# A change to a kernel

A Trainium2 kernel in raw Bass. Each change is traced through the code before it is run; then its result is given, and at the end why.

## The inputs

From the reference program:

~~~python
kernel_name = 'mk_gnn_ffn_d4_gnn_r64_d198d8'
~~~

The reference program's inputs, by name, type and shape:

~~~text
x: float32 [128, 768]
src: int32 [4224]
dst: int32 [4224]
edge_weight: float32 [4224]
L0_gnn_W1: float32 [768, 6144]
L0_gnn_a_src1: float32 [8, 768]
L0_gnn_a_dst1: float32 [8, 768]
L0_gnn_b1: float32 [6144]
L0_gnn_W2: float32 [6144, 768]
L0_gnn_a_src2: float32 [1, 768]
L0_gnn_a_dst2: float32 [1, 768]
L0_gnn_b2: float32 [768]
L0_ffn_v_w: float32 [768]
L0_ffn_v_b: float32 []
L0_ffn_gate_w: float32 [768, 8]
L0_ffn_gate_b: float32 [8]
L0_ffn_w1: float32 [8, 768, 48]
L0_ffn_b1: float32 [8, 48]
L0_ffn_w2: float32 [8, 48, 768]
L0_ffn_b2: float32 [8, 768]
L0_ffn_out_w: float32 [2, 768]
L0_ffn_out_b: float32 [768]
L0_ffn_bk_scale: float32 [768]
L1_gnn_W: float32 [768, 768]
L1_gnn_b: float32 [768]
L1_ffn_Wg: float32 [768, 4]
L1_ffn_bg: float32 [4]
L1_ffn_Wge: float32 [4, 768, 8]
L1_ffn_bge: float32 [4, 8]
L1_ffn_W1: float32 [32, 768, 48]
L1_ffn_b1: float32 [32, 48]
L1_ffn_W2: float32 [32, 48, 768]
L1_ffn_b2: float32 [32, 768]
L2_gnn_Wd: float32 [768, 24]
L2_gnn_bd: float32 [24]
L2_gnn_Wu: float32 [24, 768]
L2_gnn_bu: float32 [768]
L2_gnn_W1: float32 [768, 256]
L2_gnn_b1: float32 [256]
L2_gnn_W2: float32 [256, 768]
L2_gnn_b2: float32 [768]
L2_ffn_w_in: float32 [64, 768]
L2_ffn_g_in: float32 [768]
L2_ffn_w_out: float32 [768, 32]
L2_ffn_g_out: float32 [32]
L3_gnn_W1: float32 [768, 768]
L3_gnn_b1: float32 [768]
L3_gnn_W2: float32 [768, 768]
L3_gnn_b2: float32 [768]
L3_ffn_wq: float32 [768, 768]
L3_ffn_bq: float32 [768]
L3_ffn_wk: float32 [768, 768]
L3_ffn_bk: float32 [768]
L3_ffn_wv: float32 [768, 768]
L3_ffn_bv: float32 [768]
L3_ffn_wo: float32 [768, 768]
L3_ffn_bo: float32 [768]
L3_ffn_ln1_g: float32 [768]
L3_ffn_ln1_b: float32 [768]
L3_ffn_ln2_g: float32 [768]
L3_ffn_ln2_b: float32 [768]
L3_ffn_fc1_w: float32 [48, 768]
L3_ffn_fc1_b: float32 [48]
L3_ffn_fc2_w: float32 [768, 48]
L3_ffn_fc2_b: float32 [768]
L3_ffn_r_ln_g: float32 [768]
L3_ffn_r_ln_b: float32 [768]
L3_ffn_r_in_w: float32 [512, 768]
L3_ffn_r_in_b: float32 [512]
L3_ffn_r_o1_w: float32 [512, 1024]
L3_ffn_r_o1_b: float32 [512]
L3_ffn_r_o2_w: float32 [256, 512]
L3_ffn_r_o2_b: float32 [256]
L3_ffn_r_o3_w: float32 [4, 256]
L3_ffn_r_o3_b: float32 [4]
L3_ffn_lra_down: float32 [3, 256, 768]
L3_ffn_lra_up: float32 [3, 768, 256]
~~~

## The kernel

This version passes the check below. Parts that the changes do not touch are left out, as marked.

~~~python
import concourse.bass as bass
from concourse import mybir
from contextlib import ExitStack
F32 = mybir.dt.float32
BF16 = mybir.dt.bfloat16
I32 = mybir.dt.int32
ALU = mybir.AluOpType
ACT = mybir.ActivationFunctionType
AX = mybir.AxisListType
P = 128
D = 768
C = D // P
# ... lines 13 to 15 left out
EC = EDGES // P
HEADS1 = 8
WIN = 512
# ... lines 19 to 31 left out
BIT = 32
RHD = 512
AH, AD = 12, 64
MLP = 48
HALVES = ((0, WIN), (WIN, D))
EVEN = D // 2
POSITION = [0, 4, 1, 5, 2, 6, 3, 7, 8, 10, 9, 11]
COLS = {}
# ... lines 40 to 42 left out
    COLS[_name] = (_at, _at + _n)
    _at += _n
NCOLS = _at
ROWS = {}
_at = 0
for _name, _n in (("l0_b1", H0), ("l2_b1", HID2), ("l0_gate", E0 + 1), ("l1_gate", G1N + G1N * E1N),
                  ("g_out", BIT), ("r_o3_b", 4)):
# ... lines 50 to 52 left out
UNITS = [
# ... lines 54 to 59 left out
    [("l2_w1", 0, P, C * HID2), ("l2_w2", 1536, P, 2 * D), ("l2_win", 3072, P, C * 2 * BIT),
# ... lines 61 to 65 left out
    [("r_o1", 0, P, 8 * RHD), ("fc1", 8 * RHD, P, C * MLP)],
# ... lines 67 to 73 left out
(U_L0, U_L1, U_L1W1A, U_L1W1B, U_L1W2A, U_L1W2B, U_L2, U_L3A, U_L3B, U_RIN, U_Q, U_RO1, U_K, U_V,
 U_O, U_DOWN, U_UP) = range(len(UNITS))
def build(nc, a, out):
    ctx = ExitStack()
    with ctx:
# ... lines 79 to 85 left out
        xn = sb("xn", [P, D])
        xT = sb("xT", [P, C, P])
        g1 = sb("g1", [P, D])
# ... lines 89 to 93 left out
        avec = sb("avec", [P, 2 * D])
# ... lines 95 to 97 left out
        cols = sb("cols", [P, NCOLS])
# ... lines 99 to 122 left out
        identb = sb("identb", [P, P], BF16)
        combT = sb("combT", [P, P])
        cells = sb("cells", [P, 128])
        bias1 = sb("bias1", [P, 2])
        zT = sb("zT", [P, P])
# ... lines 128 to 131 left out
        ps = ctx.enter_context(nc.psum_tensor("ps", [P, 8 * WIN], F32))
        def bank(n, w=WIN, off=0, rows_=P):
            return ps[0:rows_, n * WIN + off:n * WIN + off + w]
# ... lines 135 to 140 left out
        ident = shiftm[:, P:2 * P]
# ... lines 142 to 149 left out
        w_in_q = g2[:, 256:448].bitcast(BF16)
        w_out_q = g3[0:BIT, 256:640].bitcast(BF16)
        bits = h2[:, 0:384].bitcast(BF16)
        bitsT = h2[:, 384:768].bitcast(BF16)
        SMALL = 16 * 7
        S = {}
        def s(name):
            if name not in S:
                S[name] = sem(name)
            return S[name]
        for name in ("x_in w1_first0_in w1_first1_in w1_first2_in w1_first3_in w1_first4_in cols_in graph_in small_in avec_in w1_in0 w1_in1 w2_in0 w2_in1 w2_used hprod "
                     "h_rows alpha_ready score_sum negmax exped "
                     "attn_ready attnT_ps attnT_ready agg_ready z_ready z_neg z_exp elu_ready "
                     "dve_step pool_step act_step out_done").split():
            s(name)
        for n in range(SLOTS):
            s(f"slot{n}_in")
        landed, filled = [], [0] * SLOTS
        for u, parts in enumerate(UNITS):
            slot = (FIRST_SLOT + u) % SLOTS
            filled[slot] += 16 * len(parts)
            landed.append((slot, filled[slot]))
        released = [("l0_weights_used", 1), ("rows_ps", 6), ("hid_mm", 3), ("hid_mm", 5), ("w2a_used", 1),
                    ("rows_ps", 8), ("rows_ps", 10), ("early_ps", 3), ("rows_ps", 14)]
        def unit(u, name, rearr=None, **kw):
            slot = landed[u][0]
            for part, c0, parts, n in UNITS[u]:
                if part == name:
                    v = ring[0:parts, slot, c0:c0 + n]
                    return v.rearrange(rearr, **kw) if rearr else v
            raise KeyError(name)
        def wait_unit(eng, u):
            slot, value = landed[u]
            eng.wait_ge(S[f"slot{slot}_in"], value)
        cell_at = {}
        def cell(name, n=1):
            if name not in cell_at:
                cell_at[name] = sum(w for _, w in cell_at.values()), n
            lo, w = cell_at[name]
            assert w == n and lo + n <= 128
            return cells[:, lo:lo + n]
        twice, both_var, both_root = cell("twice"), cell("both_var", 2), cell("both_root", 2)
        fc1w = unit(U_RO1, "fc1", "p (c n) -> p c n", c=C)
        fold_row = tk[0:2].rearrange("p a b -> p (a b)")[:, 0:MLP]
        fold_rows, mlp = att[:, 0, 0:2 * MLP], att[:, 1, :]
        fc2T = h1[:, 0:C * (MLP + 1)]
        lower, upper = slice(0, MLP + 1), slice(64, 64 + MLP + 1)
        woT, wo_mid = h1[:, 512:512 + C * BIT], h1[0:2 * BIT, D:D + EVEN]
        y_two = g1[:, 2 * P:2 * P + 2 * BIT]
# ... lines 199 to 204 stand in the diff
        wuT, up_first = attnT[:].rearrange("p a b -> p (a b)")[:, 0:C * (DOWN + 1)], att[0:DOWN + 1].rearrange("p a b -> p (a b)")
        def col(name, i=None, n=1):
            lo, hi = COLS[name]
            return cols[:, lo:hi] if i is None else cols[:, lo + i:lo + i + n]
        def row(name):
            lo, hi = ROWS[name]
            return rows[:, lo:hi]
        def wait(eng, name, value):
            if value >= 1:
                eng.wait_ge(s(name), value)
# ... lines 215 to 222 left out
        def broadcast_row(src, n):
            return src.rearrange("(o n) -> o n", o=1).broadcast_to([P, n])
        @block.sync
        def _(sp):
            def load_avec(h):
                wait(sp, "alpha_ready", h)
                sp.dma_start(avec[:], a["gat_a"][bass.ds(h, 1), :].broadcast_to([P, 2 * D])).then_inc(S["avec_in"], 16)
# ... lines 230 to 280 left out
        def _(pool):
            def link(ins):
                chained(pool, "pool_step", ins)
            def inverse_root(k, root=rstd[:], of=var[:], half=mhalf):
                pool.wait_ge(s("var_ready"), k)
# ... lines 286 to 294 left out
            pool.tensor_copy(identb[:], ident).then_inc(s("constants"), 1)
# ... lines 296 to 298 left out
            pool.memset(zT[:], 1.0).then_inc(s("constants"), 1)
# ... lines 300 to 308 left out
            def residual_bias(k, bias):
# ... lines 310 to 312 left out
                else:
                    pool.wait_ge(s("adj_scaled"), 1)
# ... lines 315 to 317 left out
            def inverse_degree_root(n):
                pool.wait_ge(s("degree"), n + 1)
                pool.tensor_tensor(cell("deg_root", 2)[:, n:n + 1], cell("degree", 2)[:, n:n + 1], mhalf[:], ALU.pow) \
# ... lines 321 to 333 left out
            pool.tensor_tensor(g3[0:11, :], g2[0:11, :], g1[0:11, :], ALU.mult).then_inc(s("tail_ready"), 1)
# ... lines 335 to 347 left out
            pool.dma_start(g1[0:G1N * E1N, :], a["l1_b2"]).then_inc(s("in_b2"), 16)
# ... lines 349 to 351 left out
            pool.dma_start(g4[0:BIT, :], a["l2_wout"]).then_inc(s("in_wout"), 16)
# ... lines 353 to 359 left out
            load_row(avec[:, 0:D], "l3_b1")
            load_row(avec[:, D:2 * D], "bv")
# ... lines 362 to 365 left out
            pool.tensor_scalar(cell("act_cap"), twice, 127.0 / QUANT_EPS, None, ALU.mult).then_inc(s("cap_ready"), 1)
# ... lines 367 to 371 left out
            pool.dma_start(row0[upper, EVEN:D], a["fc2"][:, EVEN:D]).then_inc(s("in_fc2"), 16)
            inverse_root(10, both_root, both_var, mhalf2[:])
            load_row(avec[:, 0:D], "bo")
            inverse_root(11)
        @block.scalar
        def _(act):
            def copy(dst, src):
                return nc.scalar.activation(dst, src, ACT.Copy)
            def link(ins):
                chained(act, "act_step", ins)
            def part_T(k):
                for n in (0, 2):
                    act.wait_ge(s("T_ps"), 3 * k - 2 + n)
                    copy(xT[:, 2 * n:2 * n + 2, :], bank(4 + n, 2 * P).rearrange("p (c n) -> p c n", n=P)) \
                        .then_inc(s("T_outer_ready"), 1)
            def affine_T(name, dst, vectors, signal):
                for value, chunks in ((1, (0, 1)), (3, (4,))):
                    act.wait_ge(s(name), value)
                    for c in chunks:
                        last = nc.scalar.activation(dst[:, c * P:(c + 1) * P], hat_at(c), ACT.Identity,
                                                    bias=col(vectors + "_b", c), scale=col(vectors + "_g", c))
                    last.then_inc(s(signal + "_outer"), 1)
            def head_rows(h, par):
# ... lines 395 to 398 left out
                copy(h1[:, par * D:(par + 1) * D], head_psum(par)).then_inc(S["h_rows"], 1)
# ... lines 400 to 403 left out
            def head_attnT(h, par):
                wait(act, "attnT_ps", h + 1)
                copy(attnT[:, par, :], bank(7, P, 384)).then_inc(S["attnT_ready"], 1)
# ... lines 407 to 418 left out
            act.dma_start(cols[:], a["cols"]).then_inc(S["cols_in"], 16)
            act.wait_ge(s("constants"), 1)
            nc.scalar.activation(cell("scrap"), mhalf[:], ACT.Exp)
# ... lines 422 to 430 left out
            act.dma_start(bias1[0:DOWN, 0:1], a["bd"]).then_inc(S["small_in"], 16)
            act.dma_start(bias1[0:MLP, 1:2], a["fc1_b"]).then_inc(S["small_in"], 16)
# ... lines 433 to 436 left out
            copy(h1[:, 0:WIN], bank(4)).then_inc(s("gat2_rows"), 1)
# ... lines 438 to 445 left out
            copy(h1[:, H0:2 * H0], ps[:, 4 * WIN:4 * WIN + H0]).then_inc(s("hidT"), 1)
            act.wait_ge(s("l2_ps"), 1)
            copy(wuT, bank(6, C * (DOWN + 1))).then_inc(s("l2_copied"), 1)
            act.wait_ge(s("l2_ps"), 2)
            copy(up_first, bank(1, HID2, 0, DOWN + 1)).then_inc(s("l2_copied"), 1)
# ... lines 451 to 460 left out
            def hidden_T(g):
                act.wait_ge(s("hid_ps"), g + 2)
                copy(h2[:, g * H0:(g + 1) * H0], bank(4 + g % 2, H0)).then_inc(s("hidT"), 1)
# ... lines 464 to 471 left out
            act.wait_ge(s("early_ps"), 1)
            copy(woT, bank(7, C * BIT)).then_inc(s("early_copied"), 1)
            part_T(5)
            act.wait_ge(s("l2_ps"), 3)
            act.wait_ge(s("constants"), 5)
            nc.scalar.activation(zT[0:DOWN, :], bank(7, P, 0, DOWN), ACT.Relu, bias=bias1[0:DOWN, 0:1]) \
                .then_inc(s("l2_copied"), 1)
            act.wait_ge(s("early_ps"), 2)
            for t in range(4):
# ... lines 481 to 486 stand in the diff
            act.wait_ge(s("var_ready"), 6)
            for lo, hi in ((0, D // 2), (D // 2, D)):
                nc.scalar.activation(xn[:, lo:hi], x[:, lo:hi], ACT.Identity, bias=mv[:, 0:1], scale=-1.0) \
# ... lines 490 to 514 stand in the diff
            copy(fc2T, bank(7, C * (MLP + 1))).then_inc(s("mlp_copied"), 1)
            nc.scalar.activation(cell("scrap"), mhalf[:], ACT.Gelu)
            affine_T("zhatT_ps", xT[:].rearrange("p c n -> p (c n)"), "r_ln", "xrT")
            act.wait_ge(s("xb_ready"), 4)
            act.wait_ge(s("mlp_ps"), 4)
            for part in (lower, upper):
                copy(row1[part, 0:EVEN], ps[part, 2 * WIN:2 * WIN + EVEN]).then_inc(s("mlp_copied"), 1)
            affine_T("zhatT_ps", g1, "ln1", "xaT")
            for f in range(4):
                act.wait_ge(s("rin_ps"), f + 1)
# ... lines 525 to 527 left out
            nc.scalar.activation(mean_rows, bank(0), ACT.Copy, scale=1.0 / BIT).then_inc(s("mean_copied"), 1)
# ... lines 529 to 536 left out
            for h in range(AH):
# ... lines 538 to 541 left out
                nc.scalar.activation(h1[:, h * P:(h + 1) * P], score_ps(h), ACT.Exp,
                                     bias=cell("s_negmax", AH)[:, h:h + 1], scale=AD ** -0.5,
                                     accum_out=cell("s_sum", AH)[:, h:h + 1]).then_inc(s("sexp"), 1)
            for g in range(3):
                act.wait_ge(s("pT_ps"), g + 1)
                copy(h2[:, g * 512:(g + 1) * 512], bank((4, 5, 3)[g])).then_inc(s("pT_ready"), 1)
            for n in (0, 2):
                act.wait_ge(s("oT_ps"), n + 1)
                copy(xT[:, 2 * n:2 * n + 2, :], bank(n, 2 * P).rearrange("p (c n) -> p c n", n=P)) \
                    .then_inc(s("o_outer_ready"), 1)
            nc.scalar.activation(cell("scrap"), mhalf[:], ACT.Gelu)
            for n in (0, 2):
                act.wait_ge(s("T_ps"), 22 + n)
                copy(xT[:, 2 * n:2 * n + 2, :], bank((6, 7, 4)[n], 2 * P).rearrange("p (c n) -> p c n", n=P)) \
                    .then_inc(s("T_outer_ready"), 1)
            act.wait_ge(s("mlp_rows"), 1)
            nc.scalar.activation(fold_rows[:, 0:MLP], fold_rows[:, MLP:2 * MLP], ACT.Gelu).then_inc(s("mlp_copied"), 1)
            act.wait_ge(s("mlp_ps"), 6)
            copy(zT[:], bank(5, P, 2 * P)).then_inc(s("mlp_copied"), 1)
            sel = cell("selected", 3)
            act.wait_ge(s("rank_ps"), 2)
            for k, lo, hi in ((1, EVEN, 512), (2, 512, D)):
                nc.scalar.activation(g4[:, lo:hi], even(2, 1)[:, lo - EVEN:hi - EVEN], ACT.Copy, scale=sel[:, k:k + 1]) \
# ... lines 565 to 567 left out
        def _(dve):
            def link(ins):
                chained(dve, "dve_step", ins)
# ... lines 571 to 576 left out
            def whiten(k):
                link(nc.vector.bn_aggr(mv[:], stats[:].rearrange("p a b -> p (a b)")))
                nc.vector.tensor_scalar(var[:], mv[:, 1:2], LN_EPS, None, ALU.add).then_inc(s("var_ready"), 1)
# ... lines 580 to 585 left out
            def centre(k):
                link(nc.vector.bn_aggr(mv[:], stats[:].rearrange("p a b -> p (a b)")))
                nc.vector.tensor_scalar(var[:], mv[:, 1:2], LN_EPS, None, ALU.add).then_inc(s("var_ready"), 1)
                for lo, hi in ((0, D // 2), (D // 2, D)):
                    nc.vector.tensor_scalar(xn[:, lo:hi], x[:, lo:hi], mv[:, 0:1], None, ALU.subtract) \
# ... lines 591 to 594 left out
            def affine_T(name, dst, vectors, signal):
                for value, chunks in ((2, (2, 3)), (4, (5,))):
                    dve.wait_ge(s(name), value)
                    for c in chunks:
# ... lines 599 to 601 left out
            def part_T(k):
                dve.wait_ge(s("T_ps"), 3 * k - 1)
                nc.vector.tensor_copy(xT[:, 2:4, :], bank(5, 2 * P).rearrange("p (c n) -> p c n", n=P)) \
# ... lines 605 to 608 left out
            normalise(1, xn, x, "xn_ready")
# ... lines 610 to 612 left out
            iota_rows = iotab.unsqueeze(1).broadcast_to([P, EC, P])
            part_T(1)
            for n, dst in ((0, oh_dst), (1, oh_src[:, 0])):
                nc.vector.tensor_tensor(dst, iota_rows, idxb[:, n, :].unsqueeze(2).broadcast_to([P, EC, P]),
                                        ALU.is_equal).then_inc(s("onehots"), 1)
            def head_alphas(h, par):
# ... lines 619 to 622 left out
                link(nc.vector.tensor_tensor_reduce(g3[:], hp, avec[:, 0:D], 1.0, 0.0, ALU.mult, ALU.add,
                                                    alpha[:, par, 0:1]))
                nc.vector.tensor_tensor_reduce(g4[:], hp, avec[:, D:2 * D], 1.0, 0.0, ALU.mult, ALU.add,
# ... lines 626 to 643 left out
            def head_z(h):
# ... lines 645 to 647 left out
                nc.vector.tensor_tensor(g1[:].rearrange("p (c n) -> p c n", n=P),
                                        ps[:, 6 * WIN:6 * WIN + D].rearrange("p (c n) -> p c n", n=P),
                                        b1.unsqueeze(2).broadcast_to([P, C, P]), ALU.add).then_inc(S["z_ready"], 1)
                wait(dve, "z_ready", h + 1)
                nc.vector.tensor_scalar(g2[:], g1[:], 0.0, None, ALU.min).then_inc(S["z_neg"], 1)
# ... lines 653 to 689 left out
            def weigh_edges(n):
                for at in range(20 * n, min(20 * n + 20, 3 * EC)):
                    e, k = at // 3, at % 3
                    last_ = nc.vector.tensor_scalar(oh_src[:, 1 + k, e, :], iotab, idxb[:, 1, e:e + 1], ewb[:, k, e:e + 1],
                                                    ALU.is_equal, ALU.mult)
                last_.then_inc(s("ew_rows"), 1)
# ... lines 696 to 724 left out
            def add_residual(k, at, base, worth_each=None):
                for n, (lo, hi) in enumerate(HALVES):
                    dve.wait_ge(s("rows_ps"), 2 * k - 1 + n)
# ... lines 728 to 869 left out
            normalise(3, xn, x, "xn_ready")
# ... lines 871 to 889 left out
            def hidden_bias(g):
                dve.wait_ge(s("hid_mm"), g + 2)
                scaled(h1[:, g * H0:(g + 1) * H0], bank(g, H0), avec[:, g * H0:(g + 1) * H0]).then_inc(s("hid_ready"), 1)
# ... lines 893 to 910 left out
            wabs, worth, winv = cell("w_abs", 2), cell("w_worth", 2), cell("w_inverse", 2)
            nc.vector.tensor_reduce(wabs[:, 0:1], w_in, AX.X, ALU.add, apply_absolute_value=True).then_inc(s("wsum_ready"), 1)
            nc.vector.tensor_reduce(wabs[0:BIT, 1:2], g4[0:BIT, :], AX.X, ALU.add, apply_absolute_value=True) \
                .then_inc(s("wsum_ready"), 1)
            dve.wait_ge(s("wsum_ps"), 1)
            for n, size in enumerate((2 * BIT * D, BIT * D)):
                link(nc.vector.tensor_scalar(worth[:, n:n + 1], bank(7, 1, P + n), 1.0 / size, QUANT_EPS, ALU.mult, ALU.max))
            link(nc.vector.reciprocal(winv, worth))
            link(nc.vector.tensor_scalar(g1[:, 0:384], w_in, winv[:, 0:1], ROUND, ALU.mult, ALU.add))
            link(nc.vector.tensor_scalar(g1[:, 0:384], g1[:, 0:384], ROUND, 1.0, ALU.subtract, ALU.min))
            nc.vector.tensor_scalar(w_in_q, g1[:, 0:384], -1.0, None, ALU.max).then_inc(s("w_quantised"), 1)
            dve.wait_ge(s("w_quantised"), 1)
            link(nc.vector.tensor_scalar(g1[0:BIT, :], g4[0:BIT, :], winv[0:BIT, 1:2], ROUND, ALU.mult, ALU.add))
            link(nc.vector.tensor_scalar(g1[0:BIT, :], g1[0:BIT, :], ROUND, 1.0, ALU.subtract, ALU.min))
            nc.vector.tensor_scalar(w_out_q, g1[0:BIT, :], -1.0, None, ALU.max).then_inc(s("w_quantised"), 1)
            dve.wait_ge(s("w_quantised"), 2)
            w_mean = cell("w_mean")[0:BIT, :]
            link(nc.vector.tensor_reduce(w_mean, w_out_q, AX.X, ALU.add))
            link(nc.vector.tensor_scalar(w_mean, w_mean, 1.0 / D, None, ALU.mult))
            nc.vector.tensor_scalar(g1[0:BIT, :], w_out_q, w_mean, None, ALU.subtract).then_inc(s("w_quantised"), 1)
            dve.wait_ge(s("w_quantised"), 3)
            add_residual(4, 0, x)
            normalise(5, xn, x, "xn_ready")
            part_T(5)
            dve.wait_ge(s("l2_ps"), 4)
            nc.vector.tensor_copy(g2[:, 0:HID2], bank(0, HID2)).then_inc(s("node_rows"), 1)
            dve.wait_ge(s("l2_ps"), 5)
            nc.vector.tensor_scalar(g1[:, 0:HID2], bank(1, HID2), 0.0, None, ALU.max).then_inc(s("node_rows"), 1)
            dve.wait_ge(S["xb_ready"], 3)
            third = D // 3
            for n, at in enumerate(third_at):
# ... lines 942 to 944 left out
                else:
                    dve.wait_ge(s("rows_ps"), 10)
# ... lines 947 to 955 left out
            largest, scale, square = cell("act_max"), cell("act_scale"), cell("square")
            link(nc.vector.bn_aggr(mv[:], thirds[:].rearrange("p a b -> p (a b)")))
            nc.vector.tensor_scalar(var[:], mv[:, 1:2], 1.0 + RMS_EPS, RMS_EPS * LN_EPS, ALU.mult, ALU.add) \
                .then_inc(s("var_ready"), 1)
            dve.wait_ge(s("in_g_in"), 16)
            link(nc.vector.scalar_tensor_tensor(out=g1[:], in0=x[:], scalar=mv[:, 0:1], in1=row0[:], op0=ALU.subtract,
                                                op1=ALU.mult))
            link(nc.vector.tensor_reduce(largest, g1[:], AX.X, ALU.max, apply_absolute_value=True))
            def integers(dst, tmp, n, parts):
                cuts = [(k * n // parts, (k + 1) * n // parts) for k in range(parts)]
                for lo, hi in cuts:
                    nc.vector.tensor_scalar(tmp[:, lo:hi], tmp[:, lo:hi], scale, ROUND, ALU.mult, ALU.add) \
# ... lines 968 to 971 left out
                    nc.vector.tensor_scalar(dst[:, lo:hi], tmp[:, lo:hi], ROUND, 127.0, ALU.subtract, ALU.min) \
                        .then_inc(s("bits_ready"), 1)
            def worth_of(n, root, dst):
                link(nc.vector.tensor_scalar(largest, largest, root, QUANT_EPS, ALU.mult, ALU.max))
                return nc.vector.scalar_tensor_tensor(out=dst, in0=largest, scalar=1.0 / 127.0, in1=worth[:, n:n + 1],
                                                      op0=ALU.mult, op1=ALU.mult)
            link(nc.vector.reciprocal(scale, largest))
            dve.wait_ge(s("cap_ready"), 1)
            link(nc.vector.tensor_scalar(scale, scale, 127.0, cell("act_cap"), ALU.mult, ALU.min))
# ... lines 981 to 990 stand in the diff
            nc.vector.tensor_scalar(var[:], square, 1.0 / BIT, RMS_EPS, ALU.mult, ALU.add).then_inc(s("var_ready"), 1)
            link(nc.vector.tensor_tensor(y_gain, y, row("g_out"), ALU.mult))
            link(nc.vector.tensor_reduce(largest, y_gain, AX.X, ALU.max, apply_absolute_value=True))
            link(nc.vector.tensor_scalar(scale, largest, 1.0 / 127.0, None, ALU.mult))
            link(nc.vector.reciprocal(scale, scale))
            dve.wait_ge(s("rstd_ready"), 7)
            link(nc.vector.scalar_tensor_tensor(out=scale, in0=rstd[:], scalar=127.0 / QUANT_EPS, in1=scale, op0=ALU.mult,
                                                op1=ALU.min))
            integers(bits_y, y_gain, BIT, 1)
            link(worth_of(1, rstd[:], cell("unit_out")))
            dve.wait_ge(s("bits_ready"), 3)
            nc.vector.tensor_scalar(y_two.rearrange("p (a b) -> p a b", b=BIT), bits_y.unsqueeze(1).broadcast_to([P, 2, BIT]),
                                    cell("unit_out"), None, ALU.mult).then_inc(s("bits_ready"), 1)
            dve.wait_ge(s("bits_ps"), 3)
            nc.vector.tensor_copy(bitsT[0:BIT, 0:P], ps[0:BIT, 4 * WIN:4 * WIN + P // 2].bitcast(BF16)) \
                .then_inc(s("bitsT_ready"), 1)
            add_residual(6, 0, x, cell("unit_out"))
# ... lines 1008 to 1014 stand in the diff
            link(nc.vector.bn_aggr(mv[:], stats[:].rearrange("p a b -> p (a b)")))
            nc.vector.tensor_scalar(both_var[:, 1:2], mv[:, 1:2], 1.0 + LN_EPS, LN_EPS * LN_EPS, ALU.mult, ALU.add) \
                .then_inc(s("var_ready"), 1)
            nc.vector.tensor_scalar(both_var[:, 0:1], mv[:, 1:2], LN_EPS, None, ALU.add).then_inc(s("var_ready"), 1)
            dve.wait_ge(s("rstd_ready"), 9)
            for lo, hi in ((0, D // 2), (D // 2, D)):
                nc.vector.tensor_scalar(g1[:, lo:hi], x[:, lo:hi], mv[:, 0:1], both_root[:, 1:2], ALU.subtract, ALU.mult) \
                    .then_inc(s("zhat_ready"), 1)
            affine_T("zhatT_ps", xT[:].rearrange("p c n -> p (c n)"), "r_ln", "xrT")
            affine_T("zhatT_ps", g1, "ln1", "xaT")
            link(nc.vector.tensor_scalar(xn[:], x[:], mv[:, 0:1], both_root[:, 0:1], ALU.subtract, ALU.mult))
            def biased_T(dst, ps_at, bias):
                return nc.vector.tensor_tensor(dst.rearrange("p (c n) -> p c n", n=P),
                                               ps[:, ps_at:ps_at + D].rearrange("p (c n) -> p c n", n=P),
                                               bias.unsqueeze(2).broadcast_to([P, C, P]), ALU.add)
            dve.wait_ge(s("eT_ready"), 4)
            gmean = cell("router_mean", 4)
# ... lines 1032 to 1038 left out
            lg, bit, nbit, sel = cell("router_logits", 4), cell("bits", 2), cell("not_bits", 2), cell("selected", 3)
# ... lines 1040 to 1046 left out
            negmax, total = cell("s_negmax", AH), cell("s_sum", AH)
# ... lines 1048 to 1055 left out
            for g in range(3):
# ... lines 1057 to 1059 left out
                nc.vector.tensor_tensor(v, v, total[:, 4 * g:4 * g + 4].unsqueeze(2).broadcast_to([P, 4, P]), ALU.mult) \
                    .then_inc(s("p_ready"), 1)
            def heads_values(n):
                lo, hi = HALVES[n]
                dve.wait_ge(s("v_ps"), n + 1)
                nc.vector.tensor_tensor(g4[:, lo:hi], ps[:, 6 * WIN + lo:6 * WIN + hi], avec[:, D + lo:D + hi], ALU.add) \
# ... lines 1066 to 1069 left out
            link(nc.vector.scalar_tensor_tensor(out=g3[:], in0=avec[:, 0:D], scalar=bit[:, 0:1], in1=xn[:], op0=ALU.mult,
# ... lines 1071 to 1073 left out
            nc.vector.tensor_copy(xT[:, 2:4, :], bank(1, 2 * P).rearrange("p (c n) -> p c n", n=P)) \
                .then_inc(s("o_inner_ready"), 1)
            for n, (lo, hi) in enumerate(HALVES):
                dve.wait_ge(s("wo_ps"), n + 1)
                nc.vector.scalar_tensor_tensor(out=g1[:, lo:hi], in0=ps[:, 4 * WIN + lo:4 * WIN + hi],
# ... lines 1079 to 1081 left out
                statistics(n, g1)
            link(nc.vector.bn_aggr(mv[:], stats[:].rearrange("p a b -> p (a b)")))
            nc.vector.tensor_scalar(var[:], mv[:, 1:2], LN_EPS, None, ALU.add).then_inc(s("var_ready"), 1)
            dve.wait_ge(s("T_ps"), 23)
            nc.vector.tensor_copy(xT[:, 2:4, :], bank(7, 2 * P).rearrange("p (c n) -> p c n", n=P)) \
                .then_inc(s("T_inner_ready"), 1)
            shift = cell("mean_share")
            dve.wait_ge(s("rstd_ready"), 10)
            link(nc.vector.tensor_scalar(shift, mv[:, 0:1], rstd[:], -1.0, ALU.mult, ALU.mult))
            dve.wait_ge(s("mlp_copied"), 2)
            link(nc.vector.scalar_tensor_tensor(out=fold_rows[:, MLP:2 * MLP], in0=fold_rows[:, 0:MLP], scalar=shift,
                                                in1=fold_rows[:, MLP:2 * MLP], op0=ALU.mult, op1=ALU.add))
            dve.wait_ge(s("mlp_ps"), 5)
            nc.vector.scalar_tensor_tensor(out=fold_rows[:, MLP:2 * MLP], in0=bank(5, MLP), scalar=rstd[:],
                                           in1=fold_rows[:, MLP:2 * MLP], op0=ALU.mult, op1=ALU.add) \
                .then_inc(s("mlp_rows"), 1)
            link(nc.vector.tensor_copy(mlp, bit[:, 1:2].broadcast_to([P, P])))
            dve.wait_ge(s("mlp_copied"), 6)
            nc.vector.tensor_scalar(mlp.rearrange("p (a b) -> p a b", b=64)[:, :, 0:MLP],
                                    fold_rows[:, 0:MLP].unsqueeze(1).broadcast_to([P, 2, MLP]), bit[:, 1:2], None, ALU.mult) \
                .then_inc(s("mlp_rows"), 1)
            link(nc.vector.tensor_tensor(xb[:], x[:], g1[:], ALU.add))
            dve.wait_ge(s("rank_ps"), 1)
            for k, lo, hi in ((0, 0, 256), (1, 256, EVEN)):
                nc.vector.tensor_scalar(g4[:, lo:hi], even(2, 0)[:, lo:hi], sel[:, k:k + 1], None, ALU.mult) \
                    .then_inc(s("rank_lower"), 1)
            part_T(9)
            for n in range(2):
                dve.wait_ge(s("mlp_ps"), 7 + n)
                link(nc.vector.tensor_tensor(xb[:, n * EVEN:(n + 1) * EVEN], even(0, n), xb[:, n * EVEN:(n + 1) * EVEN],
# ... lines 1112 to 1117 left out
        def _(pe):
            mm, tr = nc.tensor.matmul, nc.tensor.transpose
            def stay_warm(n, spare=7):
                some = shiftm[:].bitcast(BF16)
                for _ in range(n):
                    mm(bank(spare), some[:, 0:P], some[:, 0:WIN], start=True, stop=True)
            def warm_until(n, name, value):
                stay_warm(n)
                pe.wait_ge(s(name), value)
            def T_at(c):
                return bank(4 + c // 2, P, c % 2 * P)
            def transpose_rows(src, name, before):
                for c in range(C):
                    if c in before:
                        pe.wait_ge(s(name), before[c])
                    last = tr(T_at(c), src[:, c * P:(c + 1) * P], ident)
                    if c % 2:
                        last.then_inc(s("T_ps"), 1)
            def aggregate(src, adjT, name, before):
                for c in range(C):
# ... lines 1138 to 1140 left out
                    if c % 2:
                        last.then_inc(s("T_ps"), 1)
# ... lines 1143 to 1156 left out
            def turn_fc2():
                pe.wait_ge(s("in_fc2"), 32)
                pe.wait_ge(s("mlp_copied"), 2)
                for c in range(C):
                    last_ = tr(bank(7, MLP + 1, c * (MLP + 1)), row0[lower, c * P:(c + 1) * P],
                               ident[0:MLP + 1, 0:MLP + 1])
                last_.then_inc(s("mlp_ps"), 1)
# ... lines 1164 to 1197 left out
            def turn_attention(h):
                wait(pe, "attn_ready", h + 1)
                wait(pe, "attnT_ready", h)
                tr(bank(7, P, 384), att[:, 1, :], ident).then_inc(S["attnT_ps"], 1)
# ... lines 1202 to 1223 left out
            def turn_adjacency(n, adjT):
                pe.wait_ge(s("adj_half"), n + 1)
                tr(bank(3, P), adjT[:], ident).then_inc(s("adj_ps"), 1)
# ... lines 1227 to 1241 left out
            def count_edges():
                pe.wait_ge(s("onehots"), 2)
                for e in range(EC):
                    last_ = mm(bank(3, P), oh_dst[:, e, :], oh_src[:, 0, e, :], start=(e == 0), stop=(e == EC - 1))
                last_.then_inc(s("counted"), 1)
# ... lines 1247 to 1278 left out
            for lo, hi in HALVES:
                mm(ps[:, lo:hi], attnT[:, 0, :], h1[:, lo:hi], start=True, stop=True).then_inc(s("rows_ps"), 1)
# ... lines 1281 to 1310 left out
            for c in range(3):
                last = tr(ps[:, 4 * WIN + c * P:4 * WIN + (c + 1) * P], h1[:, c * P:(c + 1) * P], ident)
            last.then_inc(s("hid_ps"), 1)
            shift_green(4)
            stay_warm(2, 1)
# ... lines 1316 to 1326 left out
            tr(bank(7, P, 0, 11), comb[:, 0:11], ident).then_inc(s("combT_ps"), 1)
            wait_unit(pe, U_L2)
            w = unit(U_L2, "l2_wu")
            for c in range(C):
                last = tr(bank(6, DOWN + 1, c * (DOWN + 1)), w[:, c * P:(c + 1) * P], ident[0:DOWN + 1, 0:DOWN + 1])
# ... lines 1332 to 1334 left out
            for lo, hi in HALVES:
                mm(ps[:, 2 * WIN + lo:2 * WIN + hi], combT[:], g3[:, lo:hi], start=False, stop=True) \
                    .then_inc(s("rows_ps"), 1)
            pe.wait_ge(s("adj_ready"), 2)
            w = unit(U_L2, "l2_w1", "p (c n) -> p c n", c=C)
            pe.wait_ge(s("l2_copied"), 1)
# ... lines 1341 to 1344 left out
            warm_until(1, "rstd_ready", 3)
            stay_warm(2)
            aggregate(xn, adj1T, "xn_ready", in_halves(3))
            product(3, U_L1, "l1_w", 0, "rows_ps")
            warm_until(5, "var_ready", 4)
            stay_warm(1)
            transpose_rows(xn, "xn_ready", in_halves(4))
            n36 = G1N + G1N * E1N
            for c in range(C):
                wait_T(4, c)
                last = mm(bank(7, n36), xT[:, c, :], gatew1[:, c * n36:(c + 1) * n36], start=(c == 0), stop=(c == C - 1))
            last.then_inc(s("gate_ps"), 1)
            def hidden(g):
# ... lines 1358 to 1361 left out
                for c in range(C):
                    last_ = mm(bank(g, H0), xT[:, c, :], weights[:, c, lo:lo + H0], start=(c == 0), stop=(c == C - 1))
                last_.then_inc(s("hid_mm"), 1)
            def turn_hidden(g):
# ... lines 1366 to 1368 left out
                for c in range(3):
                    last_ = tr(bank(4 + g % 2, P, c * P), h1[:, g * H0 + c * P:g * H0 + (c + 1) * P], ident)
                last_.then_inc(s("hid_ps"), 1)
            def hidden_out(g, halves=HALVES):
# ... lines 1373 to 1376 left out
                for lo, hi in halves:
                    for c in range(3):
                        last_ = mm(ps[:, lo:hi], h2[:, g * H0 + c * P:g * H0 + (c + 1) * P],
                                   weights[:, 3 * (g % 2) + c, lo:hi], start=False, stop=(g == 3 and c == 2))
                return last_
# ... lines 1382 to 1384 left out
            tr(bank(7, P, 0, 32), comb[:, 0:32], ident).then_inc(s("combT_ps"), 1)
# ... lines 1386 to 1391 left out
            for lo, hi in HALVES:
                mm(ps[:, lo:hi], combT[0:32, :], g1[0:32, lo:hi], start=True, stop=False)
# ... lines 1394 to 1397 left out
            mm(bank(7, 1, P), ones[:], cell("w_abs", 2)[:, 0:1], start=True, stop=True)
            mm(bank(7, 1, P + 1), ones[0:BIT, :], cell("w_abs", 2)[0:BIT, 1:2], start=True, stop=True) \
# ... lines 1400 to 1403 left out
            hidden_out(3, HALVES[:1]).then_inc(s("rows_ps"), 1)
            pe.wait_ge(s("w_quantised"), 3)
            for c in range(C):
                last = tr(bank(7, BIT, c * BIT), g1[0:BIT, c * P:(c + 1) * P], ident[0:BIT, 0:BIT])
            last.then_inc(s("early_ps"), 1)
            hidden_out(2, HALVES[1:])
            hidden_out(3, HALVES[1:]).then_inc(s("rows_ps"), 1)
            wait_unit(pe, U_L3A)
            pe.wait_ge(s("early_copied"), 1)
            w = unit(U_L3A, "l3_w1", "p (c n) -> p c n", c=C)
            quarter = D // 4
            for c in range(C):
                for t in range(4):
                    last = mm(ps[t * BIT:(t + 1) * BIT, 3 * WIN:3 * WIN + quarter], woT[:, c * BIT:(c + 1) * BIT],
                              w[:, c, t * quarter:(t + 1) * quarter], start=(c == 0), stop=(c == C - 1),
                              tile_position=(0, t * BIT))
            last.then_inc(s("early_ps"), 1)
            pe.wait_ge(s("residual"), 4)
            mm(bank(1, HID2), ident, row("l2_b1"), start=True, stop=False)
            transpose_rows(xn, "xn_ready", in_halves(5))
            wait_unit(pe, U_L2)
            w = unit(U_L2, "l2_wd", "p (c n) -> p c n", c=C)
            for c in range(C):
                wait_T(5, c)
                last = mm(bank(7, P, 0, DOWN), w[:, c, :], xT[:, c, :], start=(c == 0), stop=(c == C - 1))
            last.then_inc(s("l2_ps"), 1)
            w = unit(U_L2, "l2_w1", "p (c n) -> p c n", c=C)
            for c in range(C):
# ... lines 1432 to 1441 stand in the diff
            last.then_inc(s("l2_ps"), 1)
            stay_warm(2, 4)
            pe.wait_ge(s("l2_copied"), 4)
            w = unit(U_L2, "l2_w2", "p (c n) -> p c n", c=2)
            third = D // 3
            for n, at in enumerate(third_at):
                for c in range(2):
                    last = mm(ps[:, at:at + third], g3[:, c * P:(c + 1) * P], w[:, c, n * third:(n + 1) * third],
                              start=(c == 0), stop=(c == 1))
                if n < 2:
# ... lines 1452 to 1466 stand in the diff
                    if n == 0:
                        wait_T(6, c)
                    last_ = mm(even(2, n), xT[:, c, :], w[:, c, n * EVEN:(n + 1) * EVEN], start=(c == 0), stop=False)
                return last_
            early(0, range(0, 3))
            pe.wait_ge(s("constants"), 2)
# ... lines 1473 to 1485 stand in the diff
            early(1, range(0, 2))
            pe.wait_ge(s("bits_ready"), 3)
# ... lines 1488 to 1515 stand in the diff
                    pe.wait_ge(s("node_rows"), 3)
                if c == 3:
                    pe.wait_ge(s("early_copied"), 8)
                last = mm(T_at(c), xn[:, c * P:(c + 1) * P], adj1T[:], start=True, stop=True)
                if c % 2:
                    last.then_inc(s("T_ps"), 1)
            product(7, U_L3B, "l3_w2", 0, "rows_ps", between=turn_fc2)
            wait_unit(pe, U_DOWN)
            pe.wait_ge(s("mlp_copied"), 3)
            w = unit(U_DOWN, "down", "p (c n) -> p c n", c=C)
            def join_mlp(chunks):
                for c in chunks:
                    for n, part in enumerate((lower, upper)):
                        last_ = mm(ps[part, 2 * WIN:2 * WIN + EVEN], fc2T[:, c * (MLP + 1):(c + 1) * (MLP + 1)],
                                   w[:, c, n * EVEN:(n + 1) * EVEN], start=(c == 0), stop=(c == C - 1),
                                   tile_position=(0, 64 * n))
                return last_
            join_mlp(range(0, 4))
            def product_T(weights, first_bank, outs, operand, signal, emptied=None, ready=None):
                chunks = weights.shape[1]
                for o in range(outs):
# ... lines 1537 to 1541 left out
                    for c in range(chunks):
                        if o == 0 and ready is not None:
                            ready(c)
                        last_ = mm(to, weights[:, c, o * P:(o + 1) * P], operand(c), start=(c == 0), stop=(c == chunks - 1))
                    if emptied is not None or o == outs - 1:
                        last_.then_inc(s(signal), 1)
# ... lines 1548 to 1552 left out
            transpose_hats(g1, "zhat_ready", "zhatT_ps")
            join_mlp(range(4, C)).then_inc(s("mlp_ps"), 1)
            wait_unit(pe, U_RIN)
            product_T(unit(U_RIN, "r_in", "p (c n) -> p c n", c=C), 0, 4, lambda c: xT[:, c, :], "rin_ps", emptied="eT_ready",
# ... lines 1557 to 1560 left out
            pe.wait_ge(s("mlp_copied"), 5)
            product_T(unit(U_Q, "wq", "p (c n) -> p c n", c=C), 2, C, lambda c: g1[:, c * P:(c + 1) * P], "q_ps")
            wait_unit(pe, U_RO1)
            pe.wait_ge(s("gmean_ready"), 1)
            gmean = cell("router_mean", 4)
            w = unit(U_RO1, "r_o1", "p (c n) -> p c n", c=8)
            for t in range(4):
                last = mm(ps[t * BIT:(t + 1) * BIT, 0:RHD], gmean[:, t:t + 1].broadcast_to([P, BIT]), w[:, 4 + t, :],
                          start=True, stop=True, tile_position=(0, t * BIT))
# ... lines 1570 to 1580 left out
            product_T(unit(U_K, "wk", "p (c n) -> p c n", c=C), 4, C, lambda c: g1[:, c * P:(c + 1) * P], "k_ps")
# ... lines 1582 to 1597 left out
            def turn_probabilities(g):
                pe.wait_ge(s("p_ready"), g + 1)
                for h in range(4):
                    last_ = tr(bank((4, 5, 3)[g], P, h * P), h1[:, (4 * g + h) * P:(4 * g + h + 1) * P], ident)
                last_.then_inc(s("pT_ps"), 1)
# ... lines 1603 to 1605 left out
            for lo, hi in HALVES:
                for c in range(C):
                    last = mm(ps[:, 6 * WIN + lo:6 * WIN + hi], g1[:, c * P:(c + 1) * P], w[:, c, lo:hi],
# ... lines 1609 to 1619 left out
            def heads_out(c):
                for half in range(2):
                    at = POSITION[2 * c + half]
                    last_ = mm(out_at(c)[half * AD:(half + 1) * AD],
                               g4[:, c * P + half * AD:c * P + (half + 1) * AD], h2[:, at * P:(at + 1) * P],
                               start=True, stop=True, tile_position=(0, half * AD))
                return last_
# ... lines 1627 to 1645 left out
            for c in range(C):
# ... lines 1647 to 1649 left out
                if c % 2:
                    last.then_inc(s("T_ps"), 1)
            w = unit(U_DOWN, "down", "p (c n) -> p c n", c=C)
            for n in range(2):
                for c in range(C):
                    if n == 0:
                        wait_T(8, c)
                    if n == 0 and c == 4:
                        for k in range(C):
                            last = mm(bank(5, MLP), xT[:, k, :], fc1w[:, k, :], start=(k == 0), stop=(k == C - 1))
                        last.then_inc(s("mlp_ps"), 1)
                    if n == 1 and c == 4:
                        pe.wait_ge(s("mlp_rows"), 2)
                        tr(bank(5, P, 2 * P), mlp, ident).then_inc(s("mlp_ps"), 1)
                    mm(even(2, n), xT[:, c, :], w[:, c, n * EVEN:(n + 1) * EVEN], start=(c == 0), stop=False)
            pe.wait_ge(s("mlp_copied"), 7)
# ... lines 1666 to 1668 left out
            for n, part in enumerate((lower, upper)):
                mm(even(0, n), zT[part, :], row0[part, n * EVEN:(n + 1) * EVEN], start=True, stop=True,
                   tile_position=(64 * n, 0)).then_inc(s("mlp_ps"), 1)
            for c in range(C):
# ... lines 1673 to 1676 left out
                if c % 2:
                    last.then_inc(s("T_ps"), 1)
# ... lines 1679 to 1742 left out
~~~

## The check

Each version is built for the chip and then run in the instruction-level simulator with its race detector on. The run must end, and the outputs must be finite and agree with the reference within bounds. A version can fail by a data race, a semaphore race, a deadlock, NaN or inf, wrong values, a read of memory that it has not written, or a refusal by the build. The simulator fills memory that was never written with NaN and refuses most reads of bytes that still belong to an earlier tile.

## Change 1, to the kernel above

~~~diff
--- before.py
+++ after.py
@@ -199,6 +199,13 @@
         gate, y = g1[:, BIT:2 * BIT], g1[:, 3 * BIT:4 * BIT]
         mean_rows = h2[:, 0:RHD]
         third_at = (0, 2 * WIN, WIN)
+        def node_psum(n):
+            return bank(6 + n, EVEN, 128 * n)
+        def early_T(c):
+            return bank(4 + c // 4, P, c % 4 * P)
+        def bits_T(n, w=D // 4, off=0):
+            return bank(5 - n, w, 256 * (1 - n) + off)
+        bit_ps_at = lambda n, off: bank(5, n, 448 + off)
         def even(at, n):
             return bank(at + n, EVEN)
         adj_scaled = adj2T
@@ -481,6 +488,8 @@
                 last = copy(h1[t // 2 * BIT:(t // 2 + 1) * BIT, D + t % 2 * D // 4:D + (t % 2 + 1) * D // 4],
                             ps[t * BIT:(t + 1) * BIT, 3 * WIN:3 * WIN + D // 4])
             last.then_inc(s("early_copied"), 1)
+            act.wait_ge(s("mlp_ps"), 1)
+            copy(fold_row, bank(7, MLP, 0, 2)).then_inc(s("mlp_copied"), 1)
             act.wait_ge(s("l2_ps"), 6)
             copy(g3[:, 0:HID2], bank(2, HID2)).then_inc(s("l2_copied"), 1)
             nc.scalar.activation(cell("scrap"), mhalf[:], ACT.Silu)
@@ -490,25 +499,24 @@
                     .then_inc(s("early_copied"), 1)
             for n, signal in enumerate(("T_outer_ready", "T_inner_ready", "T_outer_ready")):
                 act.wait_ge(s("T_ps"), 16 + n)
-                nc.scalar.activation(xT[:, 2 * n:2 * n + 2, :], bank(4 + n, 2 * P).rearrange("p (c n) -> p c n", n=P),
+                two = bank(4 + n // 2, 2 * P, n % 2 * 2 * P)
+                nc.scalar.activation(xT[:, 2 * n:2 * n + 2, :], two.rearrange("p (c n) -> p c n", n=P),
                                      ACT.Copy, scale=-1.0).then_inc(s(signal), 1)
-            act.wait_ge(s("mlp_ps"), 1)
-            copy(fold_row, bank(7, MLP, 0, 2)).then_inc(s("mlp_copied"), 1)
             act.wait_ge(s("bits_ps"), 1)
-            copy(bitsT[:, 0:D // 2], bank(4, D // 4).bitcast(BF16)).then_inc(s("bitsT_ready"), 1)
+            copy(bitsT[:, 0:D // 2], bits_T(0).bitcast(BF16)).then_inc(s("bitsT_ready"), 1)
             act.wait_ge(s("bit_ps"), 1)
             act.wait_ge(s("unit_ready"), 1)
-            nc.scalar.activation(gate, bank(6, BIT, BIT), ACT.Silu, scale=cell("unit_in")).then_inc(s("gated"), 1)
+            nc.scalar.activation(gate, bit_ps_at(BIT, BIT), ACT.Silu, scale=cell("unit_in")).then_inc(s("gated"), 1)
             act.wait_ge(s("bits_ps"), 4)
-            copy(zT[0:2 * BIT, :], bank(6, P, 2 * P, 2 * BIT)).then_inc(s("early_copied"), 1)
+            copy(zT[0:2 * BIT, :], bank(5, P, 0, 2 * BIT)).then_inc(s("early_copied"), 1)
             for n in range(2):
                 act.wait_ge(s("early_ps"), 4 + n)
                 copy(g1[:, n * EVEN:(n + 1) * EVEN], even(2, n)).then_inc(s("early_copied"), 1)
             act.wait_ge(s("early_ps"), 7)
-            nc.scalar.activation(xn[:, EVEN:D], even(2, 1), ACT.Relu).then_inc(s("early_copied"), 1)
+            nc.scalar.activation(xn[:, EVEN:D], node_psum(1), ACT.Relu).then_inc(s("early_copied"), 1)
             part_T(7)
             act.wait_ge(s("mlp_ps"), 2)
-            copy(fold_rows, bank(7, 2 * MLP, 2 * P)).then_inc(s("mlp_copied"), 1)
+            copy(fold_rows, bank(7, 2 * MLP)).then_inc(s("mlp_copied"), 1)
             for c in range(C):
                 nc.scalar.activation(fc1w[:, c, :], fc1w[:, c, :], ACT.Copy, scale=col("ln2_g", c))
             act.wait_ge(s("mlp_ps"), 3)
@@ -981,10 +989,10 @@
             integers(bits, g1[:], D, 2)
             worth_of(0, twice, cell("unit_in")).then_inc(s("unit_ready"), 1)
             dve.wait_ge(s("bits_ps"), 2)
-            nc.vector.tensor_copy(bitsT[:, D // 2:D], bank(5, D // 4).bitcast(BF16)).then_inc(s("bitsT_ready"), 1)
+            nc.vector.tensor_copy(bitsT[:, D // 2:D], bits_T(1).bitcast(BF16)).then_inc(s("bitsT_ready"), 1)
             dve.wait_ge(s("unit_ready"), 1)
             dve.wait_ge(s("gated"), 1)
-            link(nc.vector.scalar_tensor_tensor(out=y, in0=bank(6, BIT), scalar=cell("unit_in"), in1=gate, op0=ALU.mult,
+            link(nc.vector.scalar_tensor_tensor(out=y, in0=bit_ps_at(BIT, 0), scalar=cell("unit_in"), in1=gate, op0=ALU.mult,
                                                 op1=ALU.mult))
             bits_y, y_gain = h2[:, 0:BIT // 2].bitcast(BF16), g1[:, 4 * BIT:5 * BIT]
             link(nc.vector.tensor_tensor_reduce(y_gain, y, y, 1.0, 0.0, ALU.mult, ALU.add, square))
@@ -1008,7 +1016,7 @@
             whiten(8)
             nc.vector.tensor_scalar(adj_scaled[:], adj1T[:], rstd[:], None, ALU.mult).then_inc(s("adj_scaled"), 1)
             dve.wait_ge(s("early_ps"), 6)
-            nc.vector.tensor_scalar(xn[:, 0:EVEN], even(2, 0), 0.0, None, ALU.max).then_inc(s("node_rows"), 1)
+            nc.vector.tensor_scalar(xn[:, 0:EVEN], node_psum(0), 0.0, None, ALU.max).then_inc(s("node_rows"), 1)
             part_T(7)
             dve.wait_ge(S["xb_ready"], 4)
             add_residual(7, 0, xb)
@@ -1432,10 +1440,17 @@
                 mm(bank(0, HID2), xT[:, c, :], w[:, c, :], start=(c == 0), stop=False)
             pe.wait_ge(s("l2_copied"), 3)
             mm(bank(0, HID2), zT[0:DOWN + 1, :], up_first, start=False, stop=True).then_inc(s("l2_ps"), 1)
-            stay_warm(2, 4)
+            wait_unit(pe, U_RO1)
+            def fold_mean(chunks):
+                for c in chunks:
+                    lo = COLS["ln2_g"][0] + c
+                    last_ = mm(bank(7, MLP, 0, 2), cols[:, lo:lo + C + 1:C], fc1w[:, c, :], start=(c == 0), stop=(c == C - 1))
+                return last_
+            pe.wait_ge(s("l2_copied"), 3)
+            fold_mean(range(0, 3))
             pe.wait_ge(s("node_rows"), 1)
             mm(bank(1, HID2), adj2T[:], g2[:, 0:HID2], start=False, stop=True).then_inc(s("l2_ps"), 1)
-            stay_warm(2, 4)
+            fold_mean(range(3, C)).then_inc(s("mlp_ps"), 1)
             pe.wait_ge(s("node_rows"), 2)
             for c in range(2):
                 last = mm(bank(2, P, c * P), g1[:, c * P:(c + 1) * P], adj2T[:], start=True, stop=True)
@@ -1452,15 +1467,16 @@
                     last.then_inc(s("l2_ps"), 1)
                 else:
                     last.then_inc(s("rows_ps"), 2)
-            wait_unit(pe, U_RO1)
-            for c in range(C):
-                lo = COLS["ln2_g"][0] + c
-                last = mm(bank(7, MLP, 0, 2), cols[:, lo:lo + C + 1:C], fc1w[:, c, :], start=(c == 0), stop=(c == C - 1))
-            last.then_inc(s("mlp_ps"), 1)
-            stay_warm(4, 6)
-            pe.wait_ge(s("var_ready"), 6)
-            stay_warm(2, 6)
-            transpose_rows(xn, "early_copied", {0: 3, 3: 4})
+            pe.wait_ge(s("in_l3_b1"), 16)
+            pe.wait_ge(s("mlp_copied"), 1)
+            for n in range(2):
+                mm(node_psum(n), ident, avec[:, n * EVEN:(n + 1) * EVEN], start=True, stop=False)
+            for c in range(C):
+                if c % 3 == 0:
+                    pe.wait_ge(s("early_copied"), 3 + c // 3)
+                last = tr(early_T(c), xn[:, c * P:(c + 1) * P], ident)
+                if c % 2:
+                    last.then_inc(s("T_ps"), 1)
             w = unit(U_L3A, "l3_w1", "p (c n) -> p c n", c=C)
             def early(n, chunks):
                 for c in chunks:
@@ -1473,13 +1489,13 @@
             for c in range(C):
                 if c % 3 == 0:
                     pe.wait_ge(s("bits_ready"), 1 + c // 3)
-                last = tr(bank(4 + c // 3, P // 2, c % 3 * P // 2).bitcast(BF16), bits[:, c * P:(c + 1) * P], identb[:])
+                last = tr(bits_T(c // 3, P // 2, c % 3 * P // 2).bitcast(BF16), bits[:, c * P:(c + 1) * P], identb[:])
                 if c % 3 == 2:
                     last.then_inc(s("bits_ps"), 1)
             early(0, range(3, 4))
             pe.wait_ge(s("bitsT_ready"), 2)
             for c in range(C):
-                last = mm(bank(6, 2 * BIT), bitsT[:, c * P:(c + 1) * P], w_in_q[:, c * 2 * BIT:(c + 1) * 2 * BIT],
+                last = mm(bit_ps_at(2 * BIT, 0), bitsT[:, c * P:(c + 1) * P], w_in_q[:, c * 2 * BIT:(c + 1) * 2 * BIT],
                           start=(c == 0), stop=(c == C - 1))
             last.then_inc(s("bit_ps"), 1)
             early(0, range(4, C))
@@ -1488,28 +1504,24 @@
             tr(ps[0:BIT, 4 * WIN:4 * WIN + P // 2].bitcast(BF16), h2[:, 0:BIT // 2].bitcast(BF16), identb[:]) \
                 .then_inc(s("bits_ps"), 1)
             pe.wait_ge(s("bits_ready"), 4)
-            tr(bank(6, P, 2 * P, 2 * BIT), y_two, ident).then_inc(s("bits_ps"), 1)
-            early(1, range(2, 3))
+            tr(bank(5, P, 0, 2 * BIT), y_two, ident).then_inc(s("bits_ps"), 1)
             pe.wait_ge(s("bitsT_ready"), 3)
             for lo, hi in HALVES:
                 mm(ps[:, lo:hi], bitsT[0:BIT, 0:P], w_out_q[:, lo:hi], start=True, stop=True).then_inc(s("rows_ps"), 1)
-            early(1, range(3, C)).then_inc(s("early_ps"), 1)
+            def early_out(n):
+                return mm(even(2, n), zT[n * BIT:(n + 1) * BIT, :], wo_mid[n * BIT:(n + 1) * BIT, :], start=False, stop=True,
+                          tile_position=(n * BIT, 0))
             pe.wait_ge(s("early_copied"), 5)
-            for n in range(2):
-                mm(even(2, n), zT[n * BIT:(n + 1) * BIT, :], wo_mid[n * BIT:(n + 1) * BIT, :], start=False, stop=True,
-                   tile_position=(n * BIT, 0)).then_inc(s("early_ps"), 1)
-            pe.wait_ge(s("in_l3_b1"), 16)
-            pe.wait_ge(s("mlp_copied"), 1)
+            early_out(0).then_inc(s("early_ps"), 2)
+            early(1, range(2, C))
+            early_out(1).then_inc(s("early_ps"), 1)
+            pe.wait_ge(s("adj_scaled"), 1)
             for n in range(2):
                 pe.wait_ge(s("early_copied"), 6 + n)
-                mm(even(2, n), ident, avec[:, n * EVEN:(n + 1) * EVEN], start=True, stop=False)
-            warm_until(3, "var_ready", 8)
-            pe.wait_ge(s("adj_scaled"), 1)
-            for n in range(2):
-                mm(even(2, n), adj_scaled[:], g1[:, n * EVEN:(n + 1) * EVEN], start=False, stop=True).then_inc(s("early_ps"), 1)
-            mm(bank(7, MLP, 2 * P), ident[0:2, 0:1].broadcast_to([2, P]), fold_row, start=True, stop=True)
-            mm(bank(7, MLP, 2 * P + MLP), ident[0:2, 1:2].broadcast_to([2, P]), fold_row, start=True, stop=False)
-            mm(bank(7, MLP, 2 * P + MLP), bias1[0:MLP, 1:2].broadcast_to([MLP, P]), ident[0:MLP, 0:MLP], start=False,
+                mm(node_psum(n), adj_scaled[:], g1[:, n * EVEN:(n + 1) * EVEN], start=False, stop=True).then_inc(s("early_ps"), 1)
+            mm(bank(7, MLP), ident[0:2, 0:1].broadcast_to([2, P]), fold_row, start=True, stop=True)
+            mm(bank(7, MLP, MLP), ident[0:2, 1:2].broadcast_to([2, P]), fold_row, start=True, stop=False)
+            mm(bank(7, MLP, MLP), bias1[0:MLP, 1:2].broadcast_to([MLP, P]), ident[0:MLP, 0:MLP], start=False,
                stop=True).then_inc(s("mlp_ps"), 1)
             for c in range(C):
                 if c == 0:
~~~

### Trace

1. The hunks, in order.
- Hunk 1 (199): adds `node_psum` (bank 6 columns 0-383; bank 7 columns 128-511), `early_T` (bank 4 for c 0-3, bank 5 for c 4-5), `bits_T` (n=0: bank 5 columns 256-447; n=1: bank 4 columns 0-191) and `bit_ps_at` (bank 5 from column 448).
- Hunk 2 (481): the ACT copy of `fold_row` moves ahead of the wait on `l2_ps` 6.
- Hunk 3 (490): ACT reads the new places; `node_psum(1)` replaces `even(2, 1)`; `fold_rows` comes from bank 7 columns 0-95.
- Hunks 4 and 5 (981, 1008): DVE reads `bits_T(1)`, `bit_ps_at` and `node_psum(0)`.
- Hunk 6 (1432): PE `fold_mean` replaces two `stay_warm` blocks, with `wait_unit(pe, U_RO1)` earlier.
- Hunk 7 (1452): the `l3_b1` matmuls move before the early transposes; those go through `early_T`.
- Hunks 8 and 9 (1473, 1488): bit transposes at new places; `early_out(0)` adds 2 to `early_ps` before `early(1, range(2, C))`; `adj_scaled` matmuls go to `node_psum`.

2. Fold move. `fold_mean` writes bank 7 rows 0-1. The previous reader of bank 7 there is the ACT Relu, whose increment is the third of `l2_copied`, and PE waits `l2_copied` 3. Is there a cycle with ACT's new early wait on `mlp_ps` 1? PE reaches it after `node_rows` 1, which DVE gives after `l2_ps` 4. That comes from the matmul behind `l2_copied` 3, already raised by ACT. No cycle. `fold_mean(range(0, 3))` leaves a group open in bank 7 while a matmul goes to bank 1. A `first_mm` elsewhere does not clear bank 7, so the sum survives.

3. Could the earlier `wait_unit(pe, U_RO1)` hang? There are 17 units and nine entries in `released`, which fits eight slots, units 8 to 16 each waiting for one entry. The entries match: unit 14 (`U_O`) takes unit 6's slot (`U_L2`) at `rows_ps` 10, the point where the last `l2_w2` third is done; unit 16 takes unit 8's (`U_L3B`) at `rows_ps` 14, after `product(7, U_L3B, ...)`. `U_RO1` is unit 11, entry 3, `("hid_mm", 5)`, which lies well before. No hang is found here; the issuing loop itself is left out.

4. The same table for `U_L3A`. It is unit 7, so its slot goes to unit 15, `U_DOWN`, whose entry is number 7: `("early_ps", 3)`. No hunk alters `released`. Counting `early_ps` before the change: `woT` transposes raise it to 1, the four-column-tile product to 2, and `early(1, range(3, C)).then_inc(s("early_ps"), 1)` to 3. That third increment sits on the last matmul reading `w` of `U_L3A`, so 3 means the slot is free.

5. The count after the change. 1 and 2 are as before. Then `early_out(0).then_inc(s("early_ps"), 2)` makes it 4. Only afterwards comes `early(1, range(2, C))`, which reads `w[:, c, EVEN:D]` for c = 2, 3, 4, 5 from `U_L3A`. Then `early_out(1)` makes 5, and the node matmuls 6 and 7. The later consumers' values 4, 5, 6, 7 still fit, but 3 is now passed four weight reads too soon.

6. Does anything else hold back the load of `U_DOWN`? A wait for 3 is met at 4. The load then writes `down`, C*D columns (its view is sliced to `n * EVEN:(n + 1) * EVEN`), over the slot holding `l3_w1`, also C*D columns; with units of 8 * 512 + 288 = 4384 columns sharing the ring, two pieces of 4608 columns in one slot overlap, unless a slot were over twice that size. The DMA is issued from another queue than PE. PE posts nothing between `early_out(0)` and the four matmuls that the load could need: the next signal is `early_out(1)`, after them. So the DMA write and the PE reads of chunks 2 to 5 have no order. The lines issuing the loads (230-280) are left out, but the table names the value they use. This is a race on SBUF on every schedule, whether or not the DMA's latency would in practice let PE finish.

7. PSUM banks. `early_T` puts pairs 0 and 1 in bank 4. ACT starts on pair 0 at `T_ps` 16, raised at c=1, while PE goes on to c=2 in bank 4 columns 256-383 without any wait; at c=3 it waits `early_copied` 4, which ACT raises before its copies. So an ACT read and PE writes of bank 4 are unordered, in the same quadrants. The Trainium skill's PSUM page says that a different address in the same bank and quadrant still collides and that PSUM must be guarded by bank and quadrant.

8. Two more of that kind. `early(0, range(0, 3))` waits only for pairs 0 and 1, so `bits_T(0)` in bank 5 can be written while ACT reads pair 2 from bank 5 columns 0-255. And after `node_psum(1)` raises `early_ps` 7, PE writes `bank(7, MLP)` at once while ACT reads bank 7 columns 128-511. Byte ranges are disjoint; banks are not.

9. Accumulation bits. `node_psum(1)` opens in bank 7 after `fold_mean` ends and after `mlp_copied` 1. No start=True matmul touches bank 7 until its closing matmul, which precedes `bank(7, MLP)`. Bank 6 likewise: `T_at(4)` writes it only after `node_rows` 3, DVE's read. The six `bit_ps_at` matmuls are consecutive in bank 5. The values hold here.

10. Reuse of bank 5 by `tr(bank(5, P, 0, 2 * BIT), y_two, ident)`: PE waits `bits_ready` 4, raised by DVE after its own read of `bit_ps_at` and after `gated`, ACT's read. Pair 2 was copied before `gated` in ACT's order. This one is ordered.

11. Forecast. The surest fault is step 5: `early_ps` jumps from 2 to 4 while `l3_w1` still has four chunks to read, so the load of `U_DOWN` into that slot races with PE. The bank overlaps of steps 7 and 8 point the same way and, but for the second of step 8, are met slightly earlier if counted by bank. Wrong values could follow, but the detector should speak first. A data race is expected.

Verdict before the run: it fails with a data race (chance of passing: 5 in 100).

### Result

The version failed with a data race.

~~~text
PsumBankConflict: PSUM bank conflict (core 0): Activation READ(ps) and the earlier PE WRITE(ps) both use PSUM bank 4, partitions 0-31, and nothing orders them: the earlier instruction is PE instruction #602 and engine Activation is only synchronized with PE instructions through #601.
Prior Instruction I-2287 :  PE Matmult out=[dt.float32@ps_set+2304:[[4096, 128], [1, 128]]] in=[dt.float32@shiftm_set+128:[[384, 128], [1, 128]], dt.float32@xn_set+256:[[768, 128], [1, 128]]] start_tensor_calc=True stop_tensor_calc=True is_transpose=True tile_size=(128, 128) tile_position=(0, 0) 
Current Instruction I-420 : ACT Activation wait:S[T_ps]>=16 out=[dt.float32@xT_set:[[768, 128], [1, 256]]] in=[dt.float32@ps_set+2048:[[4096, 128], [1, 256]], 0, -1, 0] func=ActivationFunctionType.Copy  update:S[T_outer_ready]++1
~~~

## Trying a fix

Step 7: ps+2304 is PE #602, `c` 2 in `early_T`; ACT reads pair 0 from ps+2048 after `T_ps` 16, knowing only #601. Each pair needs its own bank; bank 0 is idle. Steps 8 and 5 need pair 2 moved, a wait, and release at `early_ps` 5.

~~~diff
--- before.py
+++ after.py
@@ -171,5 +171,5 @@
             landed.append((slot, filled[slot]))
         released = [("l0_weights_used", 1), ("rows_ps", 6), ("hid_mm", 3), ("hid_mm", 5), ("w2a_used", 1),
-                    ("rows_ps", 8), ("rows_ps", 10), ("early_ps", 3), ("rows_ps", 14)]
+                    ("rows_ps", 8), ("rows_ps", 10), ("early_ps", 5), ("rows_ps", 14)]
         def unit(u, name, rearr=None, **kw):
             slot = landed[u][0]
@@ -203,5 +203,5 @@
             return bank(6 + n, EVEN, 128 * n)
         def early_T(c):
-            return bank(4 + c // 4, P, c % 4 * P)
+            return bank((4, 5, 0)[c // 2], P, c % 2 * P)
         def bits_T(n, w=D // 4, off=0):
             return bank(5 - n, w, 256 * (1 - n) + off)
@@ -500,5 +500,5 @@
             for n, signal in enumerate(("T_outer_ready", "T_inner_ready", "T_outer_ready")):
                 act.wait_ge(s("T_ps"), 16 + n)
-                two = bank(4 + n // 2, 2 * P, n % 2 * 2 * P)
+                two = bank((4, 5, 0)[n], 2 * P)
                 nc.scalar.activation(xT[:, 2 * n:2 * n + 2, :], two.rearrange("p (c n) -> p c n", n=P),
                                      ACT.Copy, scale=-1.0).then_inc(s(signal), 1)
@@ -1520,4 +1520,5 @@
                 pe.wait_ge(s("early_copied"), 6 + n)
                 mm(node_psum(n), adj_scaled[:], g1[:, n * EVEN:(n + 1) * EVEN], start=False, stop=True).then_inc(s("early_ps"), 1)
+            pe.wait_ge(s("early_copied"), 8)
             mm(bank(7, MLP), ident[0:2, 0:1].broadcast_to([2, P]), fold_row, start=True, stop=True)
             mm(bank(7, MLP, MLP), ident[0:2, 1:2].broadcast_to([2, P]), fold_row, start=True, stop=False)
~~~

Bank 0 was read by DVE before `var_ready` 6, and `early(0, range(4, C))` waits for pair 2 before the row matmuls reuse it. `early_ps` 5 follows the last `l3_w1` read. The `early_copied` 8 wait depends only on `early_ps` 7, already posted, so no cycle appears. The left-out uses of `tk` and of `early_ps` remain the risk; a pass is likelier than not. Chance of passing: 77 in 100.

The patched version passed the check.

The pass confirms the one-bank-per-pair placement; the patched version was not run on a chip. No run tested the wait or the `early_ps` 5 hunk alone. The patch cures the fault. A bank for each pair is one cure and not the only one: a wait by PE for ACT's copy of pair 0 before the transpose at `c` 2 would also order the reported two, though no run tried it. The patch gives up the overlap of ACT's Relu with the fold matmuls and those of chunks 0 to 2; fold matmuls placed after that loop need no added wait. The forecast's DVE reads of bank 0 rest partly on left-out lines.

## Why change 1 failed

The rule that decides is the one in the Trainium skill's PSUM page: order is owed per bank and quadrant, so disjoint columns do not help. Before the change `T_at(c)` gave each pair its own bank, and the `T_ps` increment came on the last write there.

On a chip (not run) harm comes when the two overlap in time: the page reports wrong reads and status 1004 for collisions at disjoint columns.

The trace in hindsight. The trace's forecast of a data race was right, but step 11 put another cause first: "The surest fault is step 5". The message reports the pair that step 7 named.

Step 5's counting recounts correctly (1, 2, 4, then the four reads, then 5), and the patched version releases the slot at 5, though no run reported that race. Step 6's "on every schedule" rests on left-out load lines and unit layouts, so it was not proved.

Step 8's two overlaps are likewise unreported. In the patched version pair 2 is in bank 0, away from `bits_T(0)`, and the fold matmuls wait for ACT's Relu. Its pass also supports steps 2 and 3: no hang.

To carry over. When PSUM tiles that were one bank per semaphore signal are repacked, check for each signalled read whether any access by another engine, such as a later write by the producer, falls in the same bank and quadrant with nothing to order it against the read, even at other columns. When a counted semaphore gains a larger or earlier increment, recheck every waiter on it, slot releases included.
